# A change to a kernel

A Trainium2 kernel in Tile for eight cores. Each change is traced through the code before it is run; then its result is given, and at the end why.

## The kernel

This version passes the check below.

~~~python
from concourse import mybir
import concourse.bass as bass
BF = mybir.dt.bfloat16
F32 = mybir.dt.float32
ACT = mybir.ActivationFunctionType
ALU = mybir.AluOpType
ENG = mybir.EngineType
CORES = ("core_a", "core_b", "hbm")
def input_shard_spec():
    return {"adj": (CORES, None), "x": (CORES, None), "L0_gnn_h": (CORES, None)}
def kernel(tc, ins, outs):
    nc = tc.nc
    adj, x, h = ins["adj"], ins["x"], ins["L0_gnn_h"]
    out = outs[0]
    def rows(ap):
        return ap.rearrange("(p t) f -> p (t f)", t=8)
    adj_v = adj.rearrange("(m b e) (R q k) -> b R e q m k", m=128, b=4, e=2, R=8, q=4)
    out_v = out.rearrange("(R p t) f -> p R (t f)", R=8, p=128, t=8)
    with (
        tc.sbuf_pool(name="big", bufs=1) as big,
        tc.sbuf_pool(name="land", bufs=5) as land,
        tc.sbuf_pool(name="const", bufs=1) as cp,
        tc.sbuf_pool(name="work", bufs=2) as wp,
        tc.sbuf_pool(name="gates", bufs=1) as gp,
        tc.psum_pool(name="psl1", bufs=1) as psl1,
        tc.psum_pool(name="psl0", bufs=2) as psl0,
        tc.psum_pool(name="psg", bufs=1) as psg,
        tc.psum_pool(name="pst", bufs=2) as pst,
    ):
        T = [big.tile([128, 32, 256], F32, name=f"T{b}") for b in range(4)]
        H0 = [big.tile([128, 8, 256], BF, name=f"H0_{k}") for k in range(4)]
        M1 = [big.tile([128, 8, 128], BF, name=f"M1_{t}") for t in range(8)]
        PIECES = [(0, 2), (2, 2), (4, 2), (6, 1), (7, 1)]
        Y = [H0[t // 2][:, :, (t % 2) * 128 : (t % 2 + n) * 128] for t, n in PIECES]
        xo = cp.tile([128, 8, 128], BF, name="xo")
        x_rows = rows(x)
        for k in range(2):
            nc.sync.dma_start(
                out=xo[:, 4 * k : 4 * k + 4, :].rearrange("p t f -> p (t f)"), in_=x_rows[:, 512 * k : 512 * k + 512]
            )
        ho = cp.tile([128, 8, 128], BF, name="ho")
        h0 = cp.tile([128, 8, 128], BF, name="h0")
        eps = cp.tile([128, 1], F32, name="eps")
        warm = cp.tile([128, 1], F32, name="warm")
        def stats(src, n, tag):
            st = wp.tile([128, n, 6], F32, name=f"st{tag}")
            mv = wp.tile([128, n, 2], F32, name=f"mv{tag}")
            for t in range(n):
                nc.vector.bn_stats(out=st[:, t, :], in_=src[:, t, :])
            for t in range(n):
                nc.vector.bn_aggr(out=mv[:, t, :], in_=st[:, t, :])
            return mv
        with (
            tc.collective(
                replica_groups=[list(range(8))], shared_outs=[t[:] for t in H0 + M1], sems=17
            ) as cc,
            tc.manual_schedule(engines={ENG.PE, ENG.DVE, ENG.Activation, ENG.Pool}),
        ):
            def gather(k, dst, src):
                n = cc.remote_dma_broadcast_einops(dst, src, remote_sem=cc.sems[k], repeat="R p c -> S p R c")
                cc.wait_inc(cc.sems[k], n, acquire=[dst])
            def load(k):
                t, R = divmod(k, 8)
                b, e = divmod(t, 2)
                A = land.tile([128, 4, 256], BF, name="A")
                nc.sync.dma_start(out=A[:], in_=adj_v[b, R, e])
                nc.vector.transpose(
                    out=T[b][:, 4 * R : 4 * R + 4, 128 * e : 128 * e + 128].rearrange("p c (r s) -> p s c r", s=4),
                    in_=A[:].rearrange("p s k -> p (s k)").bitcast(F32).rearrange("p (s r c) -> p s c r", s=4, c=4),
                )
            nc.vector.memset(eps[:], 1e-5)
            nc.vector.memset(warm[:], 1.0)
            nc.scalar.activation(warm[:], warm[:], ACT.Sqrt)
            def ln0_stats(k):
                mv = stats(xo[:, 2 * k : 2 * k + 2, :], 2, f"a{k}")
                sd = wp.tile([128, 2], F32, name=f"sd{k}")
                nc.scalar.activation(sd[:], mv[:, :, 1], ACT.Sqrt, bias=eps[:])
                return mv, sd
            def ln0_apply(k, mv, sd):
                rs = wp.tile([128, 2], F32, name=f"rs{k}")
                nc.vector.reciprocal(out=rs[:], in_=sd[:])
                hk = h0[:, 2 * k : 2 * k + 2, :]
                if k % 2 == 0:
                    for t in range(2):
                        nc.vector.tensor_scalar(
                            out=hk[:, t, :], in0=xo[:, 2 * k + t, :], scalar1=mv[:, t, 0:1], scalar2=rs[:, t : t + 1],
                            op0=ALU.subtract, op1=ALU.mult,
                        )
                    nc.vector.tensor_scalar_max(out=hk, in0=hk, scalar1=0.0)
                else:
                    nn = wp.tile([128, 2], F32, name=f"nn{k}")
                    nc.vector.scalar_tensor_tensor(
                        out=nn[:], in0=mv[:, :, 0], scalar=-1.0, in1=rs[:], op0=ALU.mult, op1=ALU.mult
                    )
                    for t in range(2):
                        nc.scalar.activation(
                            hk[:, t, :], xo[:, 2 * k + t, :], ACT.Relu, bias=nn[:, t : t + 1], scale=rs[:, t : t + 1]
                        )
                gather(k, H0[k][:], hk.rearrange("p t f -> p (t f)"))
            s0, s1 = ln0_stats(0), ln0_stats(1)
            ln0_apply(0, *s0)
            s2 = ln0_stats(2)
            ln0_apply(1, *s1)
            s3 = ln0_stats(3)
            ln0_apply(2, *s2)
            ln0_apply(3, *s3)
            nc.scalar.activation(warm[:], warm[:], ACT.Sigmoid)
            wn = cp.tile([128, 8, 128], BF, name="wn")
            wt = cp.tile([128, 8, 128], BF, name="wt")
            bias = cp.tile([128, 4], F32, name="bias")
            idf = cp.tile([128, 128], F32, name="idf")
            idb = cp.tile([128, 128], BF, name="idb")
            nc.gpsimd.memset(idf[:], 0.0)
            nc.gpsimd.affine_select(
                out=idf[:], in_=idf[:], compare_op=ALU.not_equal, fill=1.0, base=0,
                pattern=[[-1, 128]], channel_multiplier=1,
            )
            nc.gpsimd.memset(wn[:, 7, :], 0.0)
            nc.gpsimd.dma_start(out=ho[:].rearrange("p t f -> p (t f)"), in_=rows(h))
            nc.gpsimd.dma_start(out=wn[:, 0, :], in_=ins["L1_gnn_W_msg"][:, :])
            nc.gpsimd.dma_start(out=wn[:, 1:4, :], in_=ins["L1_gnn_W_ih"].rearrange("(t p) f -> p t f", p=128))
            nc.gpsimd.dma_start(out=wn[:, 4:7, :], in_=ins["L1_gnn_W_hh"].rearrange("(t p) f -> p t f", p=128))
            nc.gpsimd.dma_start(out=wn[0:3, 7, :], in_=ins["L1_gnn_b_ih"].rearrange("(o p) -> o p", o=3))
            nc.gpsimd.dma_start(out=wn[3:6, 7, :], in_=ins["L1_gnn_b_hh"].rearrange("(o p) -> o p", o=3))
            nc.gpsimd.dma_start(out=wn[6:7, 7, :], in_=ins["L1_gnn_b_msg"].rearrange("(o p) -> o p", o=1))
            wmT = wt[:, 0, :]
            wihT = [wt[:, 1 + i, :] for i in range(3)]
            whhT = [wt[:, 4 + i, :] for i in range(3)]
            bcol = cp.tile([128, 7], F32, name="bcol")
            b_r, b_z = bias[:, 0:1], bias[:, 1:2]
            b_in, b_hn, b_msg = bcol[:, 2:3], bcol[:, 5:6], bcol[:, 6:7]
            def weight_transposes():
                for t in range(8):
                    tp = pst.tile([128, 512], F32, name="tp")
                    tpb = tp[:].bitcast(BF)[:, 0:128]
                    nc.tensor.transpose(tpb, wn[:, t, :], idb[:])
                    if t < 7:
                        nc.scalar.copy(out=wt[:, t, :], in_=tpb)
                    else:
                        nc.scalar.copy(out=bcol[:], in_=tpb[:, 0:7])
                nc.gpsimd.tensor_add(out=bias[:, 0:2], in0=bcol[:, 0:2], in1=bcol[:, 3:5])
            base = cp.tile([128, 8, 128], F32, name="base")
            x1 = base
            h1 = cp.tile([128, 8, 128], BF, name="h1")
            h1T = cp.tile([128, 8, 128], BF, name="h1T")
            acc1t = [psl1.tile([128, 512], F32, name=f"acc1_{b}") for b in range(2)]
            acc1 = [acc1t[b % 2][:, (b // 2) * 256 : (b // 2) * 256 + 256] for b in range(4)]
            def adjT(b, R, c, e):
                return T[b][:, 4 * R + c, :].bitcast(BF).rearrange("p (i e)->p i e", e=2)[:, :, e]
            def l0_mm(t, R, acc, js):
                b, e = divmod(t, 2)
                for j in js:
                    nc.tensor.matmul(
                        acc[:, 0:128], lhsT=adjT(b, R, j // 2, j % 2)[:, e * 128 : e * 128 + 128],
                        rhs=H0[j // 2][:, R, (j % 2) * 128 : (j % 2) * 128 + 128],
                        start=(R == 0 and j == 0), stop=(R == 7 and j == 7), skip_group_check=True,
                    )
            mhalf = cp.tile([128, 1], F32, name="mhalf")
            nc.gpsimd.memset(mhalf[:], -0.5)
            def post(t, acc):
                xt = x1[:, t, :]
                nc.vector.scalar_tensor_tensor(
                    out=xt, in0=acc[:, 0:128], scalar=0.9, in1=xt, op0=ALU.mult, op1=ALU.add
                )
                mv = stats(x1[:, t : t + 1, :], 1, "b")
                ve = wp.tile([128, 1], F32, name="ve")
                nc.vector.tensor_scalar_add(out=ve[:], in0=mv[:, 0, 1:2], scalar1=1e-5)
                rp = wp.tile([128, 1], F32, name="rp")
                nc.gpsimd.tensor_tensor(out=rp[:], in0=ve[:], in1=mhalf[:], op=ALU.pow)
                nm = wp.tile([128, 1], F32, name="nm")
                nc.vector.tensor_scalar_mul(out=nm[:], in0=mv[:, 0, 0:1], scalar1=-1.0)
                nn = wp.tile([128, 1], F32, name="nn")
                nc.gpsimd.tensor_mul(out=nn[:], in0=nm[:], in1=rp[:])
                nc.scalar.activation(h1[:, t, :], xt, ACT.Relu, bias=nn[:], scale=rp[:])
            def m_tr(t):
                tp = pst.tile([128, 512], F32, name="tp")
                tpb = tp[:].bitcast(BF)[:, 0:128]
                nc.tensor.transpose(tpb, h1[:, t, :], idb[:])
                nc.scalar.copy(out=h1T[:, t, :], in_=tpb)
            def m_mm(t):
                mp = pst.tile([128, 512], F32, name="tp")
                nc.tensor.matmul(mp[:, 0:128], lhsT=h1T[:, t, :], rhs=wmT, start=True, stop=True)
                m = wp.tile([128, 128], BF, name="m")
                nc.scalar.copy(out=m[:], in_=mp[:, 0:128])
                gather(4 + t, M1[t][:], m[:])
            opened = set()
            def l1_mm(t, b, half, sub=None, last=False):
                c, e = divmod(t, 2)
                lo, hi = (0, 256) if sub is None else (128 * sub, 128 * sub + 128)
                for R in range(4 * half, 4 * half + 4):
                    nc.tensor.matmul(
                        acc1[b][:, lo:hi], lhsT=M1[t][:, R, :], rhs=adjT(b, R, c, e)[:, lo:hi],
                        start=(b % 2 not in opened), stop=(last and R == 4 * half + 3), skip_group_check=True,
                    )
                    opened.add(b % 2)
            def gru_pre(i):
                t, n = PIECES[i]
                w = 128 * n
                if i in (0, 2):
                    ga = psg.tile([128, 512], F32, name="ga")
                    gb = psg.tile([128, 512], F32, name="gb")
                else:
                    ga = psl0.tile([128, 512], F32, name="acc0")
                    gb = psl0.tile([128, 512], F32, name="acc0") if n == 2 else None
                hT = h1T[:, t : t + n, :].rearrange("p t f -> p (t f)")
                if n == 2:
                    g = [ga[:, 0:w], ga[:, w : 2 * w], gb[:, 0:w], gb[:, w : 2 * w]]
                else:
                    g = [ga[:, k * w : k * w + w] for k in range(4)]
                nc.tensor.matmul(g[0], lhsT=whhT[0], rhs=hT, start=True, stop=False, skip_group_check=True)
                nc.tensor.matmul(g[1], lhsT=whhT[1], rhs=hT, start=False, stop=False, skip_group_check=True)
                nc.tensor.matmul(g[3], lhsT=whhT[2], rhs=hT, start=(n == 2), stop=True, skip_group_check=True)
                return g, hT
            def l1_msg(i):
                t, n = PIECES[i]
                w = 128 * n
                msg = wp.tile([128, w], BF, name=f"msg{n}")
                o = 128 * (t % 2)
                nc.scalar.activation(msg[:], acc1[t // 2][:, o : o + w], ACT.Relu, bias=b_msg)
                return msg
            def l1_gates(i, g, hT, msg):
                t, n = PIECES[i]
                for k in (0, 2, 1):
                    nc.tensor.matmul(g[k], lhsT=wihT[k], rhs=msg[:], start=False, stop=True, skip_group_check=True)
                r, z, zc, zh, n2, nn, p1 = [
                    gp.tile([128, 128 * n], dt, name=f"{nm}{n}")
                    for nm, dt in (
                        ("gr", F32), ("gz", F32), ("gzc", F32), ("gzh", BF), ("gn2", F32), ("gnn", F32), ("gp1", BF)
                    )
                ]
                nc.scalar.activation(r[:], g[0], ACT.Sigmoid, bias=b_r)
                nc.vector.scalar_tensor_tensor(out=n2[:], in0=g[3], scalar=b_hn, in1=r[:], op0=ALU.add, op1=ALU.mult)
                nc.scalar.activation(z[:], g[1], ACT.Sigmoid, bias=b_z)
                nc.vector.tensor_add(out=n2[:], in0=n2[:], in1=g[2])
                nc.scalar.activation(nn[:], n2[:], ACT.Tanh, bias=b_in)
                nc.vector.tensor_scalar(out=zc[:], in0=z[:], scalar1=-1.0, scalar2=1.0, op0=ALU.mult, op1=ALU.add)
                nc.vector.tensor_mul(out=zh[:], in0=z[:], in1=hT)
                nc.vector.tensor_mul(out=p1[:], in0=nn[:], in1=zc[:])
                return zh, p1
            def l1_out(i, zh, p1):
                t, n = PIECES[i]
                tp = pst.tile([128, 512], F32, name="tp")
                for k, s in enumerate((zh, p1)):
                    for e in range(n):
                        nc.tensor.matmul(
                            tp[:, e * 128 : e * 128 + 128], lhsT=s[:, e * 128 : e * 128 + 128], rhs=idb[:],
                            start=(k == 0 and e == 0), stop=(k == 1), skip_group_check=True,
                        )
                yb = wp.tile([128, n, 128], BF, name=f"yb{n}")
                nc.vector.tensor_add(
                    out=yb[:], in0=tp[:, 0 : 128 * n].rearrange("p (t f) -> p t f", t=n), in1=x1[:, t : t + n, :]
                )
                gather(12 + i, Y[i], yb[:].rearrange("p t f -> p (t f)"))
                nc.sync.dma_start(out=out_v[:, :, 128 * t : 128 * (t + n)], in_=Y[i])
            ahead = list(range(64))
            def load_to(k):
                while ahead and ahead[0] <= k:
                    load(ahead.pop(0))
            LEAD = 2
            UNIT = 0.53
            units = [(t, b, half) for b in range(4) for t in range(8) for half in range(2)]
            now, ready = 12.0, {}
            def arrive(k):
                return 10.5 + 6.0 + 0.8 * max(0, k - 5) + 0.75 * max(0, k // 8 - 1)
            def fill_unit():
                for u in units:
                    t, b, half = u
                    if t < 7 and ready.get(t, 1e9) <= now and arrive(16 * b + 8 + 4 * half + 3) <= now:
                        units.remove(u)
                        l1_mm(*u)
                        return True
                return False
            load_to(2)
            nc.vector.tensor_copy(out=idb[:], in_=idf[:])
            load_to(4)
            tenth = cp.tile([128, 8, 128], F32, name="tenth")
            nc.gpsimd.tensor_scalar_mul(out=tenth[:], in0=ho[:], scalar1=0.1)
            nc.gpsimd.tensor_add(out=base[:], in0=tenth[:], in1=xo[:])
            accs, pending = {}, []
            def run_pending():
                nonlocal now
                for p in list(pending):
                    if p[0] <= now:
                        pending.remove(p)
                        p[1](*p[2:])
                        now += 0.07
            HEAD = 6
            for t in range(8):
                acc = psl0.tile([128, 512], F32, name="acc0")
                if t == 0:
                    load_to(HEAD)
                    for q in range(4):
                        for R in range(HEAD):
                            l0_mm(0, R, acc, (2 * q, 2 * q + 1))
                            now += 0.14
                    weight_transposes()
                    now = max(now, arrive(HEAD))
                for R in range(8):
                    if t == 0 and R < HEAD:
                        continue
                    k = 8 * t + R
                    load_to(k + LEAD)
                    while now < arrive(k):
                        run_pending()
                        if fill_unit():
                            now += UNIT
                        else:
                            now += 0.1
                    run_pending()
                    l0_mm(t, R, acc, range(8))
                    now += UNIT
                post(t, acc)
                pending.append((now + 2.6, m_tr, t))
                pending.append((now + 3.4, m_mm, t))
                ready[t] = now + 8.5
            while now < ready[7]:
                run_pending()
                if fill_unit():
                    now += UNIT
                else:
                    now += 0.1
            print("left", len(units), now, ready)
            for p in pending:
                p[1](*p[2:])
            rest = [u for u in units if u[0] < 7]
            def l1_rest(b, n=99):
                for u in [u for u in rest if u[1] == b][:n]:
                    l1_mm(*u)
                    rest.remove(u)
            def l1_last(i):
                t, n = PIECES[i]
                l1_rest(t // 2)
                for half in range(2):
                    l1_mm(7, t // 2, half, None if n == 2 else t % 2, half == 1)
                return l1_msg(i)
            msgs, pre, st = {}, {}, {}
            msgs[0] = l1_last(0)
            pre[0] = gru_pre(0)
            l1_rest(3, 3)
            msgs[1] = l1_last(1)
            st[0] = l1_gates(0, *pre[0], msgs[0])
            pre[1] = gru_pre(1)
            l1_rest(3, 3)
            msgs[2] = l1_last(2)
            st[1] = l1_gates(1, *pre[1], msgs[1])
            l1_rest(3)
            l1_out(0, *st[0])
            pre[2] = gru_pre(2)
            msgs[3] = l1_last(3)
            st[2] = l1_gates(2, *pre[2], msgs[2])
            l1_out(1, *st[1])
            pre[3] = gru_pre(3)
            msgs[4] = l1_last(4)
            st[3] = l1_gates(3, *pre[3], msgs[3])
            l1_out(2, *st[2])
            pre[4] = gru_pre(4)
            st[4] = l1_gates(4, *pre[4], msgs[4])
            l1_out(3, *st[3])
            l1_out(4, *st[4])
~~~

## The check

Each version is built for the chip and then run in the instruction-level simulator with its race detector on. The run must end, and the outputs must be finite and agree with the reference within bounds. A version can fail by a data race, a semaphore race, a deadlock, NaN or inf, wrong values, a read of memory that it has not written, or a refusal by the build. The simulator fills memory that was never written with NaN and refuses most reads of bytes that still belong to an earlier tile. Tile gives a tile its slot at its first write; tiles of one tag take their slots in the order in which the code first writes them, while other ready work may be reordered; a deadlock over slots is found when the kernel is built. The race detector takes semaphore waits and drains, with what follows from them, as order. Queue order serves between TensorE's matmuls and transposes, except in the row-tile case below; on another engine it does not order a compute instruction's write after an earlier compute instruction's read, whatever the distance. It also counts as data races, when nothing orders them, two engines on one PSUM bank and 32-partition quadrant, reads included; two matmuls from different row tiles of one tiling mode into one bank and quadrant; and two Pool instructions in which different Q7 cores both read or both write the same 16 partitions, the cores being counted from each operand's start partition. A wait on an engine's compute instruction covers its earlier compute instructions. Most reads of SBUF or PSUM bytes last written under another tensor's name are refused, padding included.

## Change 1, to the kernel above

~~~diff
--- before.py
+++ after.py
@@ -18,7 +18,7 @@
     out_v = out.rearrange("(R p t) f -> p R (t f)", R=8, p=128, t=8)
     with (
         tc.sbuf_pool(name="big", bufs=1) as big,
-        tc.sbuf_pool(name="land", bufs=5) as land,
+        tc.sbuf_pool(name="land", bufs=7) as land,
         tc.sbuf_pool(name="const", bufs=1) as cp,
         tc.sbuf_pool(name="work", bufs=2) as wp,
         tc.sbuf_pool(name="gates", bufs=1) as gp,
@@ -116,21 +116,24 @@
                 pattern=[[-1, 128]], channel_multiplier=1,
             )
             nc.gpsimd.memset(wn[:, 7, :], 0.0)
-            nc.gpsimd.dma_start(out=ho[:].rearrange("p t f -> p (t f)"), in_=rows(h))
-            nc.gpsimd.dma_start(out=wn[:, 0, :], in_=ins["L1_gnn_W_msg"][:, :])
-            nc.gpsimd.dma_start(out=wn[:, 1:4, :], in_=ins["L1_gnn_W_ih"].rearrange("(t p) f -> p t f", p=128))
-            nc.gpsimd.dma_start(out=wn[:, 4:7, :], in_=ins["L1_gnn_W_hh"].rearrange("(t p) f -> p t f", p=128))
-            nc.gpsimd.dma_start(out=wn[0:3, 7, :], in_=ins["L1_gnn_b_ih"].rearrange("(o p) -> o p", o=3))
-            nc.gpsimd.dma_start(out=wn[3:6, 7, :], in_=ins["L1_gnn_b_hh"].rearrange("(o p) -> o p", o=3))
-            nc.gpsimd.dma_start(out=wn[6:7, 7, :], in_=ins["L1_gnn_b_msg"].rearrange("(o p) -> o p", o=1))
+            def side_loads(k):
+                if k == 8:
+                    nc.sync.dma_start(out=ho[:].rearrange("p t f -> p (t f)"), in_=rows(h))
+                    nc.sync.dma_start(out=wn[:, 0, :], in_=ins["L1_gnn_W_msg"][:, :])
+                if k == 24:
+                    nc.sync.dma_start(out=wn[:, 1:4, :], in_=ins["L1_gnn_W_ih"].rearrange("(t p) f -> p t f", p=128))
+                    nc.sync.dma_start(out=wn[:, 4:7, :], in_=ins["L1_gnn_W_hh"].rearrange("(t p) f -> p t f", p=128))
+                    nc.sync.dma_start(out=wn[0:3, 7, :], in_=ins["L1_gnn_b_ih"].rearrange("(o p) -> o p", o=3))
+                    nc.sync.dma_start(out=wn[3:6, 7, :], in_=ins["L1_gnn_b_hh"].rearrange("(o p) -> o p", o=3))
+                    nc.sync.dma_start(out=wn[6:7, 7, :], in_=ins["L1_gnn_b_msg"].rearrange("(o p) -> o p", o=1))
             wmT = wt[:, 0, :]
             wihT = [wt[:, 1 + i, :] for i in range(3)]
             whhT = [wt[:, 4 + i, :] for i in range(3)]
             bcol = cp.tile([128, 7], F32, name="bcol")
             b_r, b_z = bias[:, 0:1], bias[:, 1:2]
             b_in, b_hn, b_msg = bcol[:, 2:3], bcol[:, 5:6], bcol[:, 6:7]
-            def weight_transposes():
-                for t in range(8):
+            def weight_transposes(ts):
+                for t in ts:
                     tp = pst.tile([128, 512], F32, name="tp")
                     tpb = tp[:].bitcast(BF)[:, 0:128]
                     nc.tensor.transpose(tpb, wn[:, t, :], idb[:])
@@ -138,7 +141,8 @@
                         nc.scalar.copy(out=wt[:, t, :], in_=tpb)
                     else:
                         nc.scalar.copy(out=bcol[:], in_=tpb[:, 0:7])
-                nc.gpsimd.tensor_add(out=bias[:, 0:2], in0=bcol[:, 0:2], in1=bcol[:, 3:5])
+                if 7 in ts:
+                    nc.gpsimd.tensor_add(out=bias[:, 0:2], in0=bcol[:, 0:2], in1=bcol[:, 3:5])
             base = cp.tile([128, 8, 128], F32, name="base")
             x1 = base
             h1 = cp.tile([128, 8, 128], BF, name="h1")
@@ -255,13 +259,14 @@
             ahead = list(range(64))
             def load_to(k):
                 while ahead and ahead[0] <= k:
+                    side_loads(ahead[0])
                     load(ahead.pop(0))
-            LEAD = 2
+            LEAD = 4
             UNIT = 0.53
             units = [(t, b, half) for b in range(4) for t in range(8) for half in range(2)]
             now, ready = 12.0, {}
             def arrive(k):
-                return 10.5 + 6.0 + 0.8 * max(0, k - 5) + 0.75 * max(0, k // 8 - 1)
+                return 23.0 + 0.8 * (k - 5) + (k >= 8) * 1.0 + (k >= 24) * 1.2 + 0.73 * max(0, k // 8 - 1)
             def fill_unit():
                 for u in units:
                     t, b, half = u
@@ -273,9 +278,6 @@
             load_to(2)
             nc.vector.tensor_copy(out=idb[:], in_=idf[:])
             load_to(4)
-            tenth = cp.tile([128, 8, 128], F32, name="tenth")
-            nc.gpsimd.tensor_scalar_mul(out=tenth[:], in0=ho[:], scalar1=0.1)
-            nc.gpsimd.tensor_add(out=base[:], in0=tenth[:], in1=xo[:])
             accs, pending = {}, []
             def run_pending():
                 nonlocal now
@@ -293,7 +295,6 @@
                         for R in range(HEAD):
                             l0_mm(0, R, acc, (2 * q, 2 * q + 1))
                             now += 0.14
-                    weight_transposes()
                     now = max(now, arrive(HEAD))
                 for R in range(8):
                     if t == 0 and R < HEAD:
@@ -307,8 +308,16 @@
                         else:
                             now += 0.1
                     run_pending()
+                    if k == 12:
+                        weight_transposes([0])
+                    if k == 30:
+                        weight_transposes(range(1, 8))
                     l0_mm(t, R, acc, range(8))
                     now += UNIT
+                    if R == 6:
+                        nc.vector.scalar_tensor_tensor(
+                            out=base[:, t, :], in0=ho[:, t, :], scalar=0.1, in1=xo[:, t, :], op0=ALU.mult, op1=ALU.add
+                        )
                 post(t, acc)
                 pending.append((now + 2.6, m_tr, t))
                 pending.append((now + 3.4, m_mm, t))
~~~

### Trace

1. The diff, in order.
   - `land` goes from `bufs=5` to `bufs=7` (tag `A`, `[128, 4, 256]` bf16).
   - Seven loads into `ho` and `wn` move from the Pool queue to the SP queue, inside `side_loads(k)` at k = 8 and k = 24.
   - `weight_transposes` takes a list `ts`; the `bias` add runs only with t = 7 (`pst` tag `tp`, `wt`, `bcol`, `bias`).
   - `load_to` calls `side_loads`; `LEAD` goes from 2 to 4; `arrive` gets a new formula.
   - `tenth` and the two Pool operations forming `base` go.
   - The early `weight_transposes()` call goes; `[0]` runs at k = 12 and 1..7 at k = 30.
   - `base[:, t, :]` is formed on VectorE at R = 6 of each t.

2. Space. One `A` is 4 × 256 × 2 = 2048 bytes per partition, so two more add 4096. `tenth` was 8 × 128 × 4 = 4096 bytes. The net growth is zero, which closes it.

3. The moved loads: can SP carry them? The Trainium skill's DMA page ties a cast to a GpSimd-issued DMA. `xo` and `A` are bf16 and were already filled from SP, so `x` and `adj` are bf16. The input dtypes of `h` and the weights are not printed. Nothing printed shows a cast, so no refusal can be asserted.

4. Are the loads traced before their readers? `load_to(HEAD)` stops at 6. At t = 0, R = 6, `load_to(k + LEAD)` is `load_to(10)`, which calls `side_loads(8)` and so loads `ho` and `wn[:, 0, :]`. The first `base` operation follows in that same trip, after `l0_mm`. `load_to(24)` at k = 20 issues the second group, and the transposes that read it come at k = 30. The memset of `wn[:, 7, :]` precedes the bias loads in the code, and Tile orders the overlapping writes. These accesses have writers before readers.

5. The `base` operation: `ho` and `xo` are bf16 SBUF tiles, `base` is fp32 SBUF, all starting at partition 0, with an immediate scalar. It is legal on VectorE. Slice t is written at R = 6 of trip t, and `post(t, acc)` reads `x1[:, t, :]`, the same tile, after R = 7. For t = 7 it is k = 62, still before `post(7)`. `l1_out` reads `x1` later still. Closed.

6. The moved transposes: who writes `wt[:, 0, :]` before its first reader? The reader is `m_mm`: `nc.tensor.matmul(mp[:, 0:128], lhsT=h1T[:, t, :], rhs=wmT, ...)`. The only writer is `nc.scalar.copy(out=wt[:, t, :], in_=tpb)` in `weight_transposes([0])`, which now sits at k = 12. The calls of `m_mm` are placed by the build-time variable `now`, so that has to be run.

7. First trips. `now` starts at 12.0. The HEAD block adds 4 × 6 × 0.14 = 3.36, giving 15.36. `arrive(6)` = 23.0 + 0.8 = 23.8, so `now` = 23.8.
   - k = 6: no wait, `l0_mm`, 24.33.
   - k = 7: `arrive` is 24.6. Three steps of 0.1 give 24.63; `l0_mm` brings 25.16.
   - `post(0)`, then pending entries: `m_tr` at 27.76, `m_mm` at 28.56; `ready[0]` = 33.66.

8. The t = 1 trips.
   - k = 8: `arrive` = 23 + 2.4 + 1.0 = 26.4. Thirteen steps give 26.46, then 26.99.
   - k = 9: `arrive` = 27.2. Three steps give 27.29, then 27.82.
   - k = 10: `arrive` = 28.0. `run_pending` finds 27.76 ≤ 27.82, so `m_tr(0)` is emitted and `now` is 27.89; two steps give 28.09, then 28.62.
   - k = 11: `arrive` = 23 + 4.8 + 1.0 = 28.8, and 28.62 < 28.8 enters the loop. `run_pending` finds 28.56 ≤ 28.62 and emits `m_mm(0)`.

   `fill_unit` never fires here, since no `ready` value is below 33.

9. Does rounding decide it? No: leaving the k = 11 loop requires `now` ≥ 28.8, and a `run_pending()` follows that loop. It would emit an entry due at 28.56 in any case. Even at k = 12, `run_pending()` stands above `if k == 12: weight_transposes([0])`. So `m_mm(0)` precedes the write of `wt` in the code.

10. Can anything else fill `wt` first? It is allocated by `wt = cp.tile([128, 8, 128], BF, name="wt")`; no memset or DMA targets it. Before the change, `weight_transposes()` ran in the t = 0 trip ahead of every `post`, which is the ordering removed. Tile's dependencies follow program order: a reader traced earlier gets a write-after-read edge towards the later copy, not a wait for it. TensorE is also under `tc.manual_schedule`, and a transpose traced at k = 12 stays behind. The matmul therefore reads `wt[:, 0, :]` with no data in it, and the tile does not even have a first write to give it a slot.

11. Remaining places. `wihT` and `whhT` are read from `gru_pre(0)` and `l1_gates`, after all trips, so k = 30 suffices. Apart from the `bias` add in `weight_transposes`, which follows the copy into `bcol`, `bias` and `bcol` are read in `l1_msg` and later, also after. `idb` is copied before the trips, so `m_tr(0)` and the transposes have it. Before `l1_out`, the `pst` tag `tp` is rotated between transposes and `m_mm` with each tile evacuated by its following copy; no cycle appears. The seven-slot `land` only loosens the load chain.

12. Weighing: the read of `wmT` at k = 11, before its writer at k = 12, holds on every schedule, because the emission order is computed in Python. It would be met at that matmul, ahead of any NaN reaching `m`, the gather or an output. The forecast is a refused read of never-written memory; a NaN report is the lesser alternative, and the dtype of the moved loads stays a small doubt.

Verdict before the run: it reads memory that it has not written, or goes out of bounds (chance of passing: 3 in 100).

### Result

The version read memory that it had not written, or went out of bounds.

~~~text
concourse.bass_interp.WorkerFailure: Worker process crashed during simulation: 1 (exit code 1), 2 (exit code 1), 3 (exit code 1), 4 (exit code 1), 5 (exit code 1), 6 (exit code 1), 7 (exit code 1), 8 (exit code 1)
Worker 1 raised RuntimeError: Attempt to read data for sbuf tensor wt_216 (id: 46) accessed memory that's uninitialized
(The other workers' errors are in this exception's `raised`, and on stderr.)
~~~

## Trying a fix

Steps 6 to 10 found this fault: the unwritten tensor `wt_216` is `wt`, read as `wmT` by `m_mm(0)` at k = 11, before `weight_transposes([0])` at k = 12. The copy must come before k = 11 and after `side_loads(8)`, traced at k = 6; k = 10 meets both.

~~~diff
--- before.py
+++ after.py
@@ -309,5 +309,5 @@
                             now += 0.1
                     run_pending()
-                    if k == 12:
+                    if k == 10:
                         weight_transposes([0])
                     if k == 30:
~~~

At k = 10 `now` is about 28.09, below the 28.56 at which `m_mm(0)` is due, so the copy into `wt[:, 0, :]` is traced first. `wn[:, 0, :]` and `idb` already have writers. The `tp` order shifts, but each `tp` tile before `l1_out` is still evacuated by its own copy, and no space is added. The remaining doubt is a fault of the moved loads or `base` operations that the crash hid; the build at least accepted those loads on SP. Chance of passing: 90 in 100.

The patched version passed the check.

The run confirms that moving `weight_transposes([0])` to k = 10 cures the fault, and that the moved loads and the new `base` operations pass the check as well; the patched version was not run on a chip. The rest of the change stays. The fixed index still rests on the constants of `arrive` and `now`. Another place to mend is the block after `run_pending()` at k = 8 or 9.

## Why change 1 failed

A read has to follow, in the code, the write that it depends on: Tile draws its dependencies in program order, so a copy traced later cannot supply an earlier matmul. Before the change, `weight_transposes()` stood in the t = 0 trip, ahead of every `post` and so of every `m_mm`. That place protected the read whatever the values of `now`.

On a chip the matmul would multiply by whatever bytes `wt` held, so messages would be wrong there too (not run); that follows from the code.

The trace in hindsight. The forecast was right. Steps 8 and 9 decided it: the emission of `m_mm(0)` in the k = 11 loop, and the `run_pending()` above `if k == 12:` as a backstop. Their numbers hold when recounted.

One remark is false, at the end of step 10: that the tile has no first write to give it a slot. The copy at k = 12 is its first write; it only comes later in the code than the read, and the version was built and run.

The dtype doubt of step 3 is settled: the build accepted the moved loads, and the patched version, which keeps them on SP, passed.

To carry over. When a preparation step is moved to a fixed loop index while its consumers are emitted from a time-ordered queue, run the queue's arithmetic to see which is emitted first.
